# A change to a kernel

A Trainium2 kernel in raw Bass for eight cores. Each change is traced through the code before it is run; then its result is given, and at the end why.

## The inputs

From the reference program:

~~~python
kernel_name = 'mk_pixart_seq_d4_seqx_r4_17e43a'
~~~

The reference program's inputs, by name, type and shape, before any split over the cores:

~~~text
x: float32 [4, 512, 256]
cond_1024: float32 [4, 256]
ctx_1024: float32 [4, 64, 256]
L0_xcond_w_ada: float32 [256, 2304]
L0_xcond_b_ada: float32 [2304]
L0_xcond_w_qkv: float32 [256, 768]
L0_xcond_b_qkv: float32 [768]
L0_xcond_w_so: float32 [256, 256]
L0_xcond_b_so: float32 [256]
L0_xcond_w_q: float32 [256, 256]
L0_xcond_b_q: float32 [256]
L0_xcond_w_kv: float32 [256, 512]
L0_xcond_b_kv: float32 [512]
L0_xcond_w_co: float32 [256, 256]
L0_xcond_b_co: float32 [256]
L0_xcond_w_m1: float32 [256, 2048]
L0_xcond_b_m1: float32 [2048]
L0_xcond_w_m2: float32 [1024, 256]
L0_xcond_b_m2: float32 [256]
L1_xcond_Wq: float32 [256, 256]
L1_xcond_bq: float32 [256]
L1_xcond_Wkv: float32 [256, 512]
L1_xcond_bkv: float32 [512]
L1_xcond_Wp: float32 [256, 256]
L1_xcond_bp: float32 [256]
L1_xcond_Wss_q: float32 [256, 512]
L1_xcond_bss_q: float32 [512]
L1_xcond_Wss_kv: float32 [256, 512]
L1_xcond_bss_kv: float32 [512]
L2_xcond_W_mod: float32 [256, 1536]
L2_xcond_b_mod: float32 [1536]
L2_xcond_W_qkv: float32 [256, 768]
L2_xcond_b_qkv: float32 [768]
L2_xcond_W_proj: float32 [256, 256]
L2_xcond_b_proj: float32 [256]
L2_xcond_W_qc: float32 [256, 256]
L2_xcond_b_qc: float32 [256]
L2_xcond_W_kvc: float32 [256, 512]
L2_xcond_b_kvc: float32 [512]
L2_xcond_W_cproj: float32 [256, 256]
L2_xcond_b_cproj: float32 [256]
L2_xcond_W_mlp1: float32 [256, 1024]
L2_xcond_b_mlp1: float32 [1024]
L2_xcond_W_mlp2: float32 [1024, 256]
L2_xcond_b_mlp2: float32 [256]
L3_xcond_adaln_w: float32 [256, 1536]
L3_xcond_adaln_b: float32 [1536]
L3_xcond_qkv_w: float32 [256, 768]
L3_xcond_qkv_b: float32 [768]
L3_xcond_sa_proj_w: float32 [256, 256]
L3_xcond_sa_proj_b: float32 [256]
L3_xcond_q_w: float32 [256, 256]
L3_xcond_q_b: float32 [256]
L3_xcond_kv_w: float32 [256, 512]
L3_xcond_kv_b: float32 [512]
L3_xcond_ca_proj_w: float32 [256, 256]
L3_xcond_ca_proj_b: float32 [256]
L3_xcond_fc1_w: float32 [256, 1024]
L3_xcond_fc1_b: float32 [1024]
L3_xcond_fc2_w: float32 [1024, 256]
L3_xcond_fc2_b: float32 [256]
~~~

## The kernel

This version passes the check below. Parts that the changes do not touch are left out, as marked.

~~~python
from contextlib import ExitStack
import concourse.bass as bass
import concourse.mybir as mybir
F32 = mybir.dt.float32
F32R = mybir.dt.float32r
ALU = mybir.AluOpType
ACT = mybir.ActivationFunctionType
AX = mybir.AxisListType
P = 128
B, SEQ, C = 4, 512, 256
CORES = 8
HALVES = CORES // B
OWN = SEQ // HALVES
LC = 64
H, D = 16, 16
CH = C // P
LANES = 2
L = SEQ // LANES
TT = L // P
ST = SEQ // P
HC = H // CH
ROW_TILE = 32
ROW_TILES = P // ROW_TILE
HR = ROW_TILE // D
HID = 1024
MC = HID // P
SHIFT = 64
TOPK = 16
SCALE = D ** -0.5
PAD = 1024
BANK = PAD // 2
RP = 8
GROUPS, GH = 4, 4
RT = 4
RK = 4
SIDES = 2
PAIRS = GH // SIDES
SIDE = P // SIDES
STACK = 3 * D
MR = STACK + 2
LOWEST = -3.4028234e38
MODS = [("L0_xcond_w_ada", "L0_xcond_b_ada", 9), ("L1_xcond_Wss_q", "L1_xcond_bss_q", 2),
        ("L1_xcond_Wss_kv", "L1_xcond_bss_kv", 2), ("L2_xcond_W_mod", "L2_xcond_b_mod", 6),
        ("L3_xcond_adaln_w", "L3_xcond_adaln_b", 6)]
NMOD = sum(n for _, _, n in MODS)
SCALES = [1, 4, 7, 9, 11, 14, 17, 20, 23]
GATES = [2, 5, 8, 15, 18, 21, 24]
FIRST_MODS = 2
ROUND = 4
ROWS = P // ROUND
MOD_GROUPS = {"early": (FIRST_MODS, 9), "late": (9, NMOD)}
COLS = [("L0_xcond_b_qkv", 4), ("L0_xcond_b_q", 2), ("L0_xcond_b_kv", 2), ("L0_xcond_b_m1", 16),
# ... lines 53 to 55 left out
NCOL = sum(k for _, k in COLS)
SITES = [
# ... lines 58 to 80 left out
SELF, CROSS, MLP = ("win", "full"), ("topk", "cross"), ("swiglu", "gelu")
LOADS = {"win": (1, 1, 2), "full": (1, 1, 2), "topk": (2, 1, 2), "cross": (2, 1, 2), "swiglu": (1, 1, 1),
         "gelu": (1, 1, 1)}
KEYS = {"win": P, "full": SEQ, "topk": LC, "cross": LC}
ONE_LANE = ("self3", "cross3", "mlp3")
BY_TILE = ("cross0", "cross3", "mlp3")
def lanes(site):
    return range(1 if site["name"] in ONE_LANE else LANES)
BLOCKS_AT_ONCE = {"swiglu": 1, "gelu": 2}
DOWN = 4
def down_blocks(i):
    return range(i * MC // DOWN, (i + 1) * MC // DOWN)
def cuts(site):
    return TT if site["name"] in BY_TILE else 1
def rounds(group):
    lo, hi = MOD_GROUPS[group]
    return [range(v, min(v + ROUND, hi)) for v in range(lo, hi, ROUND)]
def round_of(v):
    return next((g, r) for g in MOD_GROUPS for r, vecs in enumerate(rounds(g)) if v in vecs)
def before_mods(group, r):
    every = [(g, i) for g in MOD_GROUPS for i in range(len(rounds(g)))]
    n = every.index((group, r))
    return rounds(every[n - 2][0])[every[n - 2][1]] if n >= 2 else ()
def mod_slot(group, r):
    return (r + (len(rounds("early")) if group == "late" else 0)) % 2
def packed_mods(vecs):
    return f"modulations{vecs[0]}_{vecs[-1]}"
def weight_pieces(site):
    up = CH * (2 * HID if site["kind"] == "swiglu" else HID)
    return [(a_, a_ + PAD) for lo, hi in ((0, up), (16 * C, 24 * C)) for a_ in range(lo, hi, PAD)]
def projected(si, lane):
    s = SITES[si]
    if s["kind"] in CROSS:
        return ("q",)
    return ("q", "k", "v") if lane in lanes(s) else ("k", "v")
TILED = ("win", "full", "topk")
BANKS = {"win": 1, "topk": 2, "cross": 1}
def banks_of(unit):
    si, u, t, part = unit
    n = BANKS[SITES[si]["kind"]]
    return [("scores", si, u, t, part * n + i) for i in range(n)]
def units(si, u):
    kind = SITES[si]["kind"]
    tiles = range(TT) if kind in TILED else range(1)
    return [(si, u, t, part) for t in tiles for part in range(ROW_TILES // BANKS[kind])]
def tiles_of(unit):
    si, u, t, _ = unit
    return [(si, u, t)] if SITES[si]["kind"] in TILED else [(si, u, z) for z in range(TT)]
def units_of(tile):
    return [unit for unit in units(*tile[:2]) if tile in tiles_of(unit)]
WARM_UP = (3, 9, 1)
def core_units(site):
    return [(u, g) for u in lanes(site) for g in range(GROUPS)]
def last_core_values(si):
    full = [sj for sj in range(si) if SITES[sj]["kind"] == "full"][-1:]
    return [("core values", sj, u, GROUPS - 1, ST - 1) for sj in full for u in lanes(SITES[sj])]
def site_number(name):
    return [s["name"] for s in SITES].index(name)
def last_mlp(si):
    return [s["name"] for s in SITES[:si] if s["kind"] in MLP][-1]
def last_user_of_weights(site):
    same = [s for s in SITES[:site_number(site["name"])] if (s["kind"] in MLP) == (site["kind"] in MLP)]
    back = 1 if site["kind"] in MLP else 2
    return same[-back] if len(same) >= back else None
COSTS = {
    "stats": (("vector", 0.45), ("pool", 0.85)), "norm": (("vector", 0.35),), "bias": (("pool", 1.3),),
    "bias gated": (("pool", 2.0),),
    "turn in": (("tensor", 0.45), ("scalar", 0.9)), "turn in plain": (("tensor", 0.45), ("scalar", 0.55)),
    "turn in mlp": (("tensor", 0.45), ("scalar", 1.8), ("vector", 0.65)),
    "q": (("tensor", 1.75), ("scalar", 0.75)), "q full": (("tensor", 1.75), ("scalar", 0.75), ("vector", 0.85)),
    "k": (("tensor", 1.75), ("scalar", 0.75)), "k full": (("tensor", 1.75), ("scalar", 0.75), ("vector", 0.85)),
    "v": (("tensor", 1.75), ("vector", 0.65)),
    "blocks 0": (("vector", 1.1),), "blocks 1": (("scalar", 1.65),),
    "raw": (("tensor", 0.9),), "raw topk": (("tensor", 0.5),), "scores": (("vector", 1.25),),
# ... lines 155 to 171 left out
    "mod columns": (("tensor", 0.25), ("scalar", 0.2), ("pool", 0.4)), "gate": (("tensor", 0.45), ("scalar", 0.28)),
    "selectors": (("pool", 4.5),), "gather": (("tensor", 0.47), ("scalar", 0.6)),
    "raw maxima": (("tensor", 0.24),), "maxima": (("vector", 0.61),),
    "maxima rows": (("vector", 0.3), ("tensor", 0.12), ("scalar", 0.25), ("sync", 0.9), ("DMA", 2.0)),
    "raw core": (("tensor", 0.24),), "core scores": (("scalar", 0.5),), "core values": (("tensor", 0.45),),
    "core o4": (("scalar", 0.3),), "core split": (("tensor", 0.25), ("vector", 0.4)),
    "back": (("tensor", 0.45), ("scalar", 0.5)),
}
def cut(cost):
    return tuple((engine, round(0.5 * us + 0.1, 2)) for engine, us in cost)
HAND_OVER = 0.2
TABLES = {"exp": "exp", "exp win": "exp", "exp topk": "exp", "core scores": "exp", "up swiglu": "silu", "up gelu": "gelu"}
TABLE_LOAD = 1.3
PAUSE, COLD = 2.0, 3.4
ARRIVAL = {"x0": 4.3, "x1": 8.5, "self0": 11, "early": 20, "context": 20, "cross0": 26, "mlp0": 38,
           "late0": 46, "late1": 48, "late2": 51, "late3": 54}
ENGINES = ("tensor", "scalar", "vector", "pool", "sync")
SLOTS = {"bank": 8, "pr": RP, "pT": RT, "o": 2, "rk": RK, "up": 2}
LANE_STAGES = ("stats", "norm", "bias", "turn in", "q", "k", "v", "blocks", "raw", "scores", "select", "shift", "exp",
               "probs", "values", "o4", "split", "output", "up", "down", "out", "back", "gather")
UNIT_STAGES = ("scores", "select", "shift", "exp", "probs", "values")
AHEAD = {"self0": (60.3, 58.3), "cross0": (20.7, 0.7), "mlp0": (-20, -40), "cross1": (140, 58.6),
         "self2": (-503.9, -126.3), "cross2": (-601.2, 343.5), "mlp2": (22.8, 118.3), "self3": (-104.6, 2.9),
         "mlp3": (0, 1163.4)}
AHEAD_BY_STAGE = {"mods": {"early": 60, "late": -900},
# ... lines 197 to 204 left out
AHEAD_OF_ALL = {"stats": 56.4, "norm": 44.7, "turn in": 80, "q": -7, "k": 180.6, "v": -3.5, "scores": 29.4,
# ... lines 206 to 208 left out
KEEP_BUSY = {("k", "self0", 0): 5, ("out", "cross0", 0, 0): 1, ("probs", "cross0", 0, 0, 2): 7, ("q", "cross0", 1): 3,
# ... lines 210 to 222 left out
EXTRA = 0.22
class Schedule:
    def __init__(self):
        self.parts, self.needs, self.takes, self.leaves, self.table = {}, {}, {}, {}, {}
    def add(self, stage, cost, needs=(), takes=(), leaves=(), at_last=()):
        self.parts[stage] = COSTS[cost] if isinstance(cost, str) else cost
        extra = EXTRA * KEEP_BUSY.get((stage[0], SITES[stage[1]]["name"], *stage[2:]), 0)
        if extra:
            self.parts[stage] = tuple((engine, us + extra * (engine == "tensor")) for engine, us in self.parts[stage])
        self.table[stage] = TABLES.get(cost)
        for k in range(len(self.parts[stage])):
            self.needs[stage, k] = list(needs) if k == 0 else [(stage, k - 1)]
            if k == len(self.parts[stage]) - 1:
                self.needs[stage, k] += at_last
            self.takes[stage, k] = [(pool, who) for pool, who, part in takes if part == k]
            self.leaves[stage, k] = [(pool, who) for pool, who, part in leaves if part % len(self.parts[stage]) == k]
    def cost(self, stage, k):
        return self.parts[stage][k][1]
    def run(self):
        for part, needs in self.needs.items():
            self.needs[part] = list(dict.fromkeys(n if isinstance(n[0], tuple) else (n, len(self.parts[n]) - 1)
                                                  for n in needs))
        after = {part: [] for part in self.needs}
        for part, needs in self.needs.items():
# ... lines 247 to 258 left out
        first = {}
# ... lines 260 to 273 left out
        self.slot, self.before, self.order = {}, {}, {e: [] for e in ENGINES}
# ... lines 275 to 319 left out
def program_order():
    plan = Schedule()
    add = plan.add
    loaded = {"self0", "cross0", "mlp0"}
    for si, s in enumerate(SITES):
# ... lines 325 to 352 left out
    for si, s in enumerate(SITES):
        name, kind = s["name"], s["kind"]
# ... lines 355 to 362 left out
        if gated and kind in KEYS:
            add(("gate weights", si), "gate weights", needs=[("load", si)] + gated)
        before = [sj for sj in range(si) if SITES[sj]["kind"] in CROSS][-1:] if kind in CROSS else []
        if kind in CROSS:
# ... lines 367 to 379 left out
        if kind in MLP:
# ... lines 381 to 386 left out
        for u in range(LANES):
# ... lines 388 to 417 left out
            for w in projected(si, u):
                needs = turned + [("load", si)]
                if kind == "full":
                    needs += [("probs", *unit) for v in range(LANES) for unit in units(1, v)]
                for z in range(cuts(s)):
                    who = (w, si, u) if cuts(s) == 1 else (w, si, u, z)
                    cost = f"{w} full" if kind == "full" and w != "v" else w
                    add(who, cost if cuts(s) == 1 else cut(COSTS[cost]),
                        needs=needs if cuts(s) == 1 else [turned[z], ("load", si)], takes=[("bank", who, 0)],
                        leaves=[("bank", who, -1)])
# ... lines 428 to 430 left out
                for c in range(CH):
                    add(("blocks", si, u, c), f"blocks {c}", needs=[("k", si, u)])
            for t in sorted({t for _, _, t, _ in units(si, u)}):
                asked = [("q", si, u)] if cuts(s) == 1 else [("q", si, u, t)]
                keys = [("blocks", si, u, c) for c in range(CH)] if kind == "win" else [("context keys", si)]
                add(("raw", si, u, t), "raw topk" if kind == "topk" else "raw", needs=asked + keys,
                    takes=[("bank", ("scores", si, u, t, part), 0) for part in range(ROW_TILES)])
# ... lines 438 to 458 left out
                    takes=[("bank", ("o", *tile), 0) for tile in tiles_of(unit)], leaves=[("pT", unit, 0)])
# ... lines 460 to 470 left out
        first_full = [r["kind"] for r in SITES].index("full")
        free = [("out", sj, u, t) for sj in range(si) if SITES[sj]["kind"] in MLP for u in range(LANES)
                for t in range(TT)][-ST:]
        if ("selectors", first_full) not in plan.parts:
            add(("selectors", si), "selectors", needs=free)
        for u in range(LANES):
            for w in projected(si, u)[:-1]:
                for g in range(GROUPS):
                    who = ("gather", si, u, w, g)
                    add(who, "gather", needs=[(w, si, u), ("selectors", first_full)] + free, takes=[("bank", who, 0)],
                        leaves=[("bank", who, 1)])
        previous = scored = None
        for n, (u, g) in enumerate(core_units(s)):
            for m in range(PAIRS * TT):
                raw, pair = ("raw maxima", si, u, g, m), [("maxima", si, u, g, r, m) for r in range(SIDES)]
                needs = [("gather", si, v, w, g) for v, w in [(u, "q"), *((v, "k") for v in range(LANES))]] + \
                    ([previous] if previous else [])
                if m == 0 and n >= 2:
                    needs.append(("maxima rows", si, *core_units(s)[n - 2]))
                previous = raw
                add(raw, "raw maxima", needs=needs, takes=[("bank", who, 0) for who in pair])
                for who in pair:
                    add(who, "maxima", needs=[raw], leaves=[("bank", who, 0)])
            who = ("maxima rows", si, u, g)
            add(who, "maxima rows", needs=[("maxima", si, u, g, r, m) for r in range(SIDES)
                                           for m in range(PAIRS * TT)] +
                ([("maxima rows", si, *core_units(s)[n - 1])] if n else []), takes=[("bank", who, 1)],
                leaves=[("bank", who, 2)])
            for kt in range(ST):
# ... lines 500 to 523 left out
    def __init__(self, sem, known, step=1):
        self.sem, self.known, self.step = sem, known or {}, step
        self.order = {}
    def mark(self, event):
        assert event not in self.order, event
        self.order[event] = len(self.order) + 1
        return self.step
    def at(self, event):
        return self.step * self.known.get(event, 1)
    def all_of(self, events):
        return max(self.at(event) for event in events)
    def so_far(self):
        return self.step * len(self.order)
def build(nc, a, out, known):
    plan = program_order()
    order, before = plan.order, plan.before
    ctx = ExitStack()
    with ctx:
        starts = {}
        def sb(name, shape):
            starts[name] = nc.sbuf_base
            return ctx.enter_context(nc.sbuf_tensor(name, shape, F32))
        def over(name, like, shape, dt=F32, skip=0):
            return nc.alloc_sbuf_tensor_at(name, shape, dt, offset=starts[like] + skip)
# ... lines 548 to 556 left out
        parts = {"q": q_parts, "k": k_parts}
        start, half_bytes = nc.sbuf_base, GROUPS * GH * SEQ * 4
        arena = sb("arena", [P, 2 * GROUPS * GH * SEQ])
        def in_arena(name, shape, dt, part, skip=0):
            return nc.alloc_sbuf_tensor_at(name, shape, dt, offset=start + part * half_bytes + skip)
# ... lines 562 to 568 left out
        Qs = in_arena("Qs", [P, GROUPS, LANES, PAIRS, L], F32R, 0)
        Ks = in_arena("Ks", [P, GROUPS, PAIRS, SEQ], F32R, 0, lane_bytes)
# ... lines 571 to 582 left out
        pT = sb("pT", [P, RT, BANK // P, P])
        O4 = sb("O4", [P, 2, BANK])
        wA = sb("wA", [P, 2, 8 * C])
        nm = sb("nm", [P, 2, SIDES, PAIRS * TT])
        nm_parts = sb("nm_parts", [P, 2, SIDES, 2, PAIRS * TT])
        nmT = sb("nmT", [2 * GH * TT, 2, P])
        wM = sb("wM", [P, 24 * C])
        rows = sb("rows", [P, 5, C])
# ... lines 591 to 616 left out
        pads = [ctx.enter_context(nc.psum_tensor(f"pad{i}", [P, PAD], F32)) for i in range(4)]
# ... lines 618 to 624 left out
        def signal(name, step=1):
            sem = ctx.enter_context(nc.semaphore(name))
            signals[name] = Signal(sem, known.get(name), step)
            return signals[name]
# ... lines 629 to 670 left out
        def column(name, i):
            return bcol[:, col_of[name] + i:col_of[name] + i + 1]
        def modulation(vec, c):
            return modT[:, vec * CH + c:vec * CH + c + 1]
        def mod_event(vec):
            if vec < FIRST_MODS:
                return vector, ("modulation", "first")
            return pool, ("modulation", *round_of(vec))
        def cols(bank, n):
            first = bank % 2 * BANK
            return pads[bank // 2][:, first:first + n * C].rearrange("p (a b) -> p a b", a=n)
        def whole(bank):
            return pads[bank // 2][:, bank % 2 * BANK:(bank % 2 + 1) * BANK]
        bank_of = {who: i for (pool, who), i in plan.slot.items() if pool == "bank"}
# ... lines 685 to 689 left out
        def pr_read(who):
            if who[0] != "core scores":
                return "turned probs", who
            _, sj, u, g, kt, _ = who
            return "core values", sj, u, g, kt
# ... lines 695 to 698 left out
            def load_lane(u):
                sp.dma_start(x[:, u], a["x"][u]) \
                    .then_inc(load_x[u].sem, load_x[u].mark("x"))
            def load_mods(dst, vecs, ld):
                sp.dma_start(dst, a[packed_mods(vecs)]).then_inc(ld.sem, ld.mark(vecs[0]))
# ... lines 704 to 711 left out
                def w(ld, dst, src):
                    sp.dma_start(dst, src).then_inc(ld.sem, ld.mark((s["name"], len(ld.order))))
                def row(ld, dst, src):
                    w(ld, dst, src.unsqueeze(0).broadcast_to([P, C]))
# ... lines 716 to 728 left out
            def load_mod_biases(group):
                ld = load_mod_bias[group]
                for r, vecs in enumerate(rounds(group)):
                    n = len(vecs)
                    sp.dma_start(mod_bias[group][0:n * ROWS, r, :],
                                 a["modulation_biases"][vecs[0] * C:(vecs[0] + n) * C].rearrange("(j c) -> j c", c=C)
                                 .unsqueeze(1).broadcast_to([n, ROWS, C])).then_inc(ld.sem, ld.mark((group, r)))
# ... lines 736 to 819 left out
                gp.wait_ge(lw.sem, lw.at((name, LOADS[s["kind"]][2] - 1)))
# ... lines 821 to 898 left out
        def _(act):
            act.wait_ge(vector.sem, vector.at("columns"))
            act.activation(condT[:, :, :], bcol[:, ncols - CH:ncols].unsqueeze(2).broadcast_to([P, CH, ROWS]),
                           ACT.Silu) \
                .then_inc(scalar.sem, scalar.mark("condition"))
            def modulate(dst, src, vecs, c, event):
                if vecs[1] is None:
                    i = act.activation(dst, src, ACT.Copy)
                else:
                    i = act.activation(dst, src, ACT.Identity, bias=modulation(vecs[2], c),
                                       scale=modulation(vecs[1], c))
                i.then_inc(scalar.sem, scalar.mark(event))
            for what, si, *k in order["scalar"]:
# ... lines 912 to 914 left out
                if what == "turn in":
                    u, z = k
                    ts = slice(z * L // cuts(s), (z + 1) * L // cuts(s))
                    src = cols(bank_of[what, si, u, z], CH)
                    act.wait_ge(tensor.sem, tensor.at(("turned", name, u, z)))
                    if s["ln"][1] is not None:
                        made_by, event = mod_event(max(s["ln"][1:]))
                        act.wait_ge(made_by.sem, made_by.at(event))
                    if kind in MLP:
                        for c in range(CH):
                            modulate(hH[:, u, c, ts], src[:, c, ts], s["ln"], c, ("h high", name, u, z, c))
                    for c in range(CH):
                        modulate(hT[:, u, c, ts], src[:, c, ts], s["ln"], c, ("h", name, u, z, c))
                if what in ("q", "k"):
                    u, z = k[0], k[1] if k[1:] else 0
                    ts = slice(z * L // cuts(s), (z + 1) * L // cuts(s))
                    src, first = cols(bank_of[what, si, *k], CH), CH if what == "k" else 0
                    act.wait_ge(tensor.sem, tensor.at((what, name, *k)))
                    for c in range(CH):
                        if kind == "full":
                            dst = parts[what][:, 0, c, u * L:(u + 1) * L].bitcast(F32R)
                            event = ("high", name, u, what, c)
                        else:
                            dst = (qT if what == "q" else kT)[:, u, c, ts]
                            event = (what, name, u, z, c)
                        act.activation(dst, src[:, c, ts], ACT.Identity,
                                       bias=column(s.get("bq") or s["bqkv"], first + c)) \
                            .then_inc(scalar.sem, scalar.mark(event))
                if what == "blocks":
# ... lines 944 to 949 left out
                if what == "context turn":
                    act.wait_ge(tensor.sem, tensor.at(("ctx turned", name)))
                    lnv = s["ctx_ln"] or (0, None, None)
                    if lnv[1] is not None:
# ... lines 954 to 1061 left out
                    act.wait_ge(tensor.sem, tensor.at(("gathered", name, u, w, g)))
# ... lines 1063 to 1068 left out
                    i.then_inc(scalar.sem, scalar.mark(("gathered", name, u, w, g)))
# ... lines 1070 to 1083 left out
        def _(dve):
            def mine(event):
                dve.wait_ge(vector.sem, vector.at(event))
# ... lines 1087 to 1124 left out
            for what, si, *k in order["vector"]:
# ... lines 1126 to 1139 left out
                if what == "norm":
                    u, t = k
                    dve.wait_ge(pool.sem, pool.at(("rstd", name, u, t)))
                    dve.tensor_scalar(hn[:, u, t, :], x[:, u, t, :], mv[:, u, t, 0:1], rstd[:, u, t:t + 1],
                                      ALU.subtract, ALU.mult).then_inc(vector.sem, vector.mark(("normed", name, u, t)))
                    if (si, u, t) == (0, 0, TT - 1):
                        dve.wait_ge(tensor.sem, tensor.at("first mods"))
# ... lines 1147 to 1152 left out
                if what == "turn in":
# ... lines 1154 to 1156 left out
                    dve.tensor_tensor(hL[:, u, :, ts], hT[:, u, :, ts], hH[:, u, :, ts].bitcast(F32), ALU.subtract) \
                        .then_inc(vector.sem, vector.mark(("h low", name, u, z)))
                if what in ("q", "k"):
                    u = k[0]
                    ts = slice(u * L, (u + 1) * L)
                    dve.wait_ge(scalar.sem, scalar.at(("high", name, u, what, CH - 1)))
                    for c in range(CH):
                        dve.scalar_tensor_tensor(
                            out=parts[what][:, 1, c, ts].bitcast(F32R), in0=cols(bank_of[what, si, u], CH)[:, c, :],
                            scalar=column(s["bqkv"], c + (CH if what == "k" else 0)),
                            in1=parts[what][:, 0, c, ts], op0=ALU.add, op1=ALU.subtract) \
                            .then_inc(vector.sem, vector.mark(("low", name, u, what, c)))
                if what == "v":
                    u = k[0]
                    dve.wait_ge(load_v[si].sem, load_v[si].at((name, 0)))
# ... lines 1172 to 1177 left out
                if what == "mods":
                    group, r = k
                    n = len(rounds(group)[r]) * ROWS
                    dve.wait_ge(load_mod_bias[group].sem,
                                load_mod_bias[group].at((group, len(rounds(group)) - 1)))
                    dve.wait_ge(tensor.sem, tensor.at(("mod rows", group, r)))
                    for v in before_mods(group, r):
                        if v in GATES:
                            dve.wait_ge(tensor.sem, tensor.at(("gate", v)))
                    dve.tensor_tensor(mod_row[0:n, mod_slot(group, r), :], whole(bank_of[what, si, *k])[0:n, 0:C],
                                      mod_bias[group][0:n, r, :], ALU.add) \
                        .then_inc(vector.sem, vector.mark(("mod rows", group, r)))
                if what == "blocks":
                    dve.wait_ge(pool.sem, pool.at("row mask"))
# ... lines 1192 to 1254 left out
                if what == "up":
# ... lines 1256 to 1259 left out
                    for j in range(BLOCKS_AT_ONCE[kind]):
# ... lines 1261 to 1272 left out
                        dve.tensor_copy(hid[u][:, m + j, :], src) \
                            .then_inc(vector.sem, vector.mark(("hidden high", name, u, m + j)))
                        mine(("hidden high", name, u, m + j))
                        dve.tensor_tensor(hid_low[u][:, m + j, :], src, hid[u][:, m + j, :].bitcast(F32),
                                          ALU.subtract).then_inc(vector.sem, vector.mark(("hidden", name, u, m + j)))
                if what == "out":
                    branch(s, si, *k)
                if what == "maxima":
                    u, g, r, m = k
                    n = core_units(s).index((u, g))
                    dve.wait_ge(tensor.sem, tensor.at(("maxima", name, u, g, r, m)))
                    dve.tensor_reduce(nm[:, n % 2, r, m:m + 1], whole(bank_of[what, si, u, g, r, m]), AX.X, ALU.max,
                                      negate=True).then_inc(vector.sem, vector.mark(("maxima", name, u, g, r, m)))
                if what == "maxima rows":
                    u, g = k
                    n = core_units(s).index((u, g))
                    if n >= 2:
                        dve.wait_ge(tensor.sem, tensor.at(("turn", name, *core_units(s)[n - 2])))
                    dve.wait_ge(vector.sem, vector.all_of(("maxima", name, u, g, r, m) for r in range(SIDES)
                                                           for m in range(PAIRS * TT)))
                    dve.tensor_copy(nm_parts[:, n % 2, :, 0, :].bitcast(F32R), nm[:, n % 2]) \
                        .then_inc(vector.sem, vector.mark(("max high", name, u, g)))
                    mine(("max high", name, u, g))
                    dve.tensor_tensor(nm_parts[:, n % 2, :, 1, :].bitcast(F32R), nm[:, n % 2],
                                      nm_parts[:, n % 2, :, 0, :], ALU.subtract) \
                        .then_inc(vector.sem, vector.mark(("max low", name, u, g)))
                if what == "core split":
                    u, g = k
# ... lines 1301 to 1313 left out
        def _(pe):
            mm = pe.matmul
            pe.wait_ge(pool.sem, pool.at("ident"))
            def keep_busy(bank, n):
                for _ in range(n):
                    mm(whole(bank)[:, 0:P], ident[:, :], ident[:, :], start=True, stop=True)
            keep_busy(0, WARM_UP[0])
            pe.wait_ge(load_columns.sem, load_columns.at("rows"))
# ... lines 1322 to 1337 left out
            def claim(banks_, drained_by):
                for held in dict.fromkeys(holder[b] for b in banks_):
                    if held:
                        pe.wait_ge(held[0].sem, held[0].at(held[1]))
                for b in banks_:
                    holder[b] = drained_by
                keep_busy(banks_[0], extra.pop() if extra else 0)
            for what, si, *k in order["tensor"]:
# ... lines 1346 to 1351 left out
                if what == "turn in":
# ... lines 1353 to 1357 left out
                        for c in range(CH):
                            i = pe.transpose(cols(b, CH)[:, c, t * P:(t + 1) * P], hn[:, u, t, c * P:(c + 1) * P],
                                             ident[:, :])
                    i.then_inc(tensor.sem, tensor.mark(("turned", name, u, z)))
                if what in ("q", "k", "v"):
                    u, b = k[0], bank_of[what, si, *k]
                    z = k[1] if k[1:] else 0
                    q_ts = slice(z * L // cuts(s), (z + 1) * L // cuts(s))
                    claim([b], (vector, ("v", name, u)) if what == "v" else
                          (vector, ("low", name, u, what, CH - 1)) if kind == "full" else
                          (scalar, (what, name, u, z, CH - 1)))
                    pe.wait_ge(load_in[si].sem, load_in[si].at((name, LOADS[kind][0] - 1)))
                    pe.wait_ge(scalar.sem, scalar.at(("h", name, u, z, CH - 1)))
                    if what == "v":
                        for t in range(TT):
                            for c in range(CH):
                                i = mm(cols(b, TT)[:, t, :], hT[:, u, c, t * P:(t + 1) * P],
                                       pl["qkv"][:, c, 2 * C:3 * C], start=(c == 0), stop=(c == CH - 1))
                    else:
                        weights = pl["q"] if kind in CROSS else pl["qkv"]
                        first = C if what == "k" else 0
                        for m in range(CH):
                            for c in range(CH):
                                i = mm(cols(b, CH)[:, m, q_ts], weights[:, c, first + m * P:first + (m + 1) * P],
                                       hT[:, u, c, q_ts], start=(c == 0), stop=(c == CH - 1))
                    i.then_inc(tensor.sem, tensor.mark((what, name, *k)))
                if what == "context turn":
                    b = whole(bank_of[what, si])
                    claim([bank_of[what, si]], (scalar, ("ctx", name, CH - 1)))
# ... lines 1387 to 1392 left out
                    for c in range(CH):
                        i = pe.transpose(b[:, c * P:(c + 1) * P], src[:, c * P:(c + 1) * P], ident[:, :])
                    i.then_inc(tensor.sem, tensor.mark(("ctx turned", name)))
                if what in ("context keys", "context values"):
                    b = whole(bank_of[what, si])
# ... lines 1398 to 1574 left out
                if what == "gate":
# ... lines 1576 to 1581 left out
                    mm(whole(b)[:, 0:C], spread[0:n, v - rounds(group)[r][0], :], mod_row[0:n, mod_slot(group, r), :],
                       start=True, stop=True).then_inc(tensor.sem, tensor.mark(("gate", v)))
                if what == "gather":
                    u, w, g = k
                    b, ts = bank_of[what, si, *k], slice(u * L, (u + 1) * L)
                    c, first = divmod(GH * g, HC)
                    claim([b], (scalar, ("gathered", name, u, w, g)))
                    pe.wait_ge(pool.sem, pool.all_of(("pick", *which, j) for which, copies in picks.items()
                                                     for j in copies))
                    pe.wait_ge(scalar.sem, scalar.at(("high", name, u, w, c)))
                    pe.wait_ge(vector.sem, vector.at(("low", name, u, w, c)))
                    for j in range(PAIRS):
                        hs = slice(first + SIDES * j, first + SIDES * (j + 1))
                        for low in range(2):
                            i = mm(cols(b, PAIRS)[:, j, :],
                                   pick[:, pick_of[w, low], hs].rearrange("p h r d -> p (h r d)"),
                                   parts[w][:, low, c, ts].bitcast(F32R), start=(low == 0), stop=(low == 1))
                    i.then_inc(tensor.sem, tensor.mark(("gathered", name, u, w, g)))
                if what == "raw maxima":
                    u, g, m = k
                    j, t = divmod(m, TT)
                    for r in range(SIDES):
                        claim([bank_of["maxima", si, u, g, r, m]], (vector, ("maxima", name, u, g, r, m)))
                    if m == 0:
                        pe.wait_ge(scalar.sem, scalar.all_of(
                            ("gathered", name, v, w, g) for v, w in [(u, "q"), *((v, "k") for v in range(LANES))]))
                    for r in range(SIDES):
                        rs_ = slice(r * SIDE, r * SIDE + STACK)
                        mm(whole(bank_of["maxima", si, u, g, r, m]), Qs[rs_, g, u, j, t * P:(t + 1) * P],
                           Ks[rs_, g, j, :], start=True, stop=True) \
                            .then_inc(tensor.sem, tensor.mark(("maxima", name, u, g, r, m)))
                if what == "maxima rows":
                    u, g = k
                    b = bank_of[what, si, u, g]
                    claim([b], (scalar, ("maxima turned", name, u, g)))
                    pe.wait_ge(vector.sem, vector.at(("max low", name, u, g)))
                    pe.transpose(whole(b)[0:2 * GH * TT, 0:P],
                                 nm_parts[:, core_units(s).index((u, g)) % 2].rearrange("p r s m -> p (r s m)"),
                                 ident[:, :]).then_inc(tensor.sem, tensor.mark(("turn", name, u, g)))
                if what == "raw core":
# ... lines 1622 to 1625 left out
                    if kt == 0:
                        pe.wait_ge(load_max[u][g].sem, load_max[u][g].at((name, SIDES - 1)))
                    for j in range(PAIRS):
                        for r in range(SIDES):
# ... lines 1630 to 1650 left out
def kernel(**inputs):
# ... lines 1652 to 1656 left out
    def rows_on_partitions(w):
        return np.ascontiguousarray(w.reshape(-1, P, w.shape[-1]).transpose(1, 0, 2))
    weights = [s[k] for s in SITES for k in ("wqkv", "wq", "wkv", "wo", "w1", "w2") if k in s]
    mod_weights = np.concatenate([arrays[w] for w, _, _ in MODS], axis=1)
    whole = {f"in_{k}": np.ascontiguousarray(v) for k, v in arrays.items()
             if k not in by_core and k not in weights and k not in [w for w, _, _ in MODS]}
# ... lines 1663 to 1672 left out
    for core in range(CORES):
# ... lines 1674 to 1676 left out
        rows = np.concatenate(blocks + [arrays["cond_1024"][b]]).reshape(-1, P)
        by_lane = np.ascontiguousarray(own_first.reshape(LANES, TT, P, C).transpose(0, 2, 1, 3))
        maps.append(dict(whole, in_x=by_lane, in_column_rows=rows,
                         in_ctx=np.ascontiguousarray(arrays["ctx_1024"][b])))
    def program(known):
        nc = bacc.Bacc("TRN2", target_bir_lowering=False, num_devices=1)
        a = {k[3:]: nc.dram_tensor(k, v.shape, F32, kind="ExternalInput").ap() for k, v in maps[0].items()}
        out = nc.dram_tensor("out", (OWN, C), F32, kind="ExternalOutput").ap()
        return nc, build(nc, a, out, known)
# ... lines 1686 to 1691 left out
~~~

## The check

Each version is built for the chip and then run in the instruction-level simulator with its race detector on. The run must end, and the outputs must be finite and agree with the reference within bounds. A version can fail by a data race, a semaphore race, a deadlock, NaN or inf, wrong values, a read of memory that it has not written, or a refusal by the build. The simulator fills memory that was never written with NaN and refuses most reads of bytes that still belong to an earlier tile.

## Change 1, to the kernel above

~~~diff
--- before.py
+++ after.py
@@ -128,7 +128,7 @@
     return [(si, u, t)] if SITES[si]["kind"] in TILED else [(si, u, z) for z in range(TT)]
 def units_of(tile):
     return [unit for unit in units(*tile[:2]) if tile in tiles_of(unit)]
-WARM_UP = (3, 9, 1)
+WARM_UP = (3, 11, 0)
 def core_units(site):
     return [(u, g) for u in lanes(site) for g in range(GROUPS)]
 def last_core_values(si):
@@ -172,7 +172,7 @@
     "mod columns": (("tensor", 0.25), ("scalar", 0.2), ("pool", 0.4)), "gate": (("tensor", 0.45), ("scalar", 0.28)),
     "selectors": (("pool", 4.5),), "gather": (("tensor", 0.47), ("scalar", 0.6)),
     "raw maxima": (("tensor", 0.24),), "maxima": (("vector", 0.61),),
-    "maxima rows": (("vector", 0.3), ("tensor", 0.12), ("scalar", 0.25), ("sync", 0.9), ("DMA", 2.0)),
+    "maxima rows": (("vector", 0.45), ("tensor", 0.12), ("scalar", 0.25), ("sync", 0.9), ("DMA", 2.0)),
     "raw core": (("tensor", 0.24),), "core scores": (("scalar", 0.5),), "core values": (("tensor", 0.45),),
     "core o4": (("scalar", 0.3),), "core split": (("tensor", 0.25), ("vector", 0.4)),
     "back": (("tensor", 0.45), ("scalar", 0.5)),
@@ -431,7 +431,7 @@
                 for c in range(CH):
                     add(("blocks", si, u, c), f"blocks {c}", needs=[("k", si, u)])
             for t in sorted({t for _, _, t, _ in units(si, u)}):
-                asked = [("q", si, u)] if cuts(s) == 1 else [("q", si, u, t)]
+                asked = [("q", si, u)] if cuts(s) == 1 else [("q", si, u, z) for z in ([t] if kind == "topk" else range(TT))]
                 keys = [("blocks", si, u, c) for c in range(CH)] if kind == "win" else [("context keys", si)]
                 add(("raw", si, u, t), "raw topk" if kind == "topk" else "raw", needs=asked + keys,
                     takes=[("bank", ("scores", si, u, t, part), 0) for part in range(ROW_TILES)])
@@ -479,21 +479,21 @@
                     who = ("gather", si, u, w, g)
                     add(who, "gather", needs=[(w, si, u), ("selectors", first_full)] + free, takes=[("bank", who, 0)],
                         leaves=[("bank", who, 1)])
-        previous = scored = None
+        previous, scored = [None] * LANES, None
         for n, (u, g) in enumerate(core_units(s)):
-            for m in range(PAIRS * TT):
+            for m in range(PAIRS * LANES):
                 raw, pair = ("raw maxima", si, u, g, m), [("maxima", si, u, g, r, m) for r in range(SIDES)]
-                needs = [("gather", si, v, w, g) for v, w in [(u, "q"), *((v, "k") for v in range(LANES))]] + \
-                    ([previous] if previous else [])
-                if m == 0 and n >= 2:
+                v = m % LANES
+                needs = [("gather", si, u, "q", g), ("gather", si, v, "k", g)] + ([previous[v]] if previous[v] else [])
+                if n >= 2:
                     needs.append(("maxima rows", si, *core_units(s)[n - 2]))
-                previous = raw
+                previous[v] = raw
                 add(raw, "raw maxima", needs=needs, takes=[("bank", who, 0) for who in pair])
                 for who in pair:
                     add(who, "maxima", needs=[raw], leaves=[("bank", who, 0)])
             who = ("maxima rows", si, u, g)
             add(who, "maxima rows", needs=[("maxima", si, u, g, r, m) for r in range(SIDES)
-                                           for m in range(PAIRS * TT)] +
+                                           for m in range(PAIRS * LANES)] +
                 ([("maxima rows", si, *core_units(s)[n - 1])] if n else []), takes=[("bank", who, 1)],
                 leaves=[("bank", who, 2)])
             for kt in range(ST):
@@ -583,7 +583,7 @@
         pT = sb("pT", [P, RT, BANK // P, P])
         O4 = sb("O4", [P, 2, BANK])
         wA = sb("wA", [P, 2, 8 * C])
-        nm = sb("nm", [P, 2, SIDES, PAIRS * TT])
+        nm = sb("nm", [P, 2, LANES, SIDES, PAIRS * TT])
         nm_parts = sb("nm_parts", [P, 2, SIDES, 2, PAIRS * TT])
         nmT = sb("nmT", [2 * GH * TT, 2, P])
         wM = sb("wM", [P, 24 * C])
@@ -916,21 +916,22 @@
                     u, z = k
                     ts = slice(z * L // cuts(s), (z + 1) * L // cuts(s))
                     src = cols(bank_of[what, si, u, z], CH)
-                    act.wait_ge(tensor.sem, tensor.at(("turned", name, u, z)))
                     if s["ln"][1] is not None:
                         made_by, event = mod_event(max(s["ln"][1:]))
                         act.wait_ge(made_by.sem, made_by.at(event))
                     if kind in MLP:
                         for c in range(CH):
+                            act.wait_ge(tensor.sem, tensor.at(("turned", name, u, z, c)))
                             modulate(hH[:, u, c, ts], src[:, c, ts], s["ln"], c, ("h high", name, u, z, c))
                     for c in range(CH):
+                        act.wait_ge(tensor.sem, tensor.at(("turned", name, u, z, c)))
                         modulate(hT[:, u, c, ts], src[:, c, ts], s["ln"], c, ("h", name, u, z, c))
                 if what in ("q", "k"):
                     u, z = k[0], k[1] if k[1:] else 0
                     ts = slice(z * L // cuts(s), (z + 1) * L // cuts(s))
                     src, first = cols(bank_of[what, si, *k], CH), CH if what == "k" else 0
-                    act.wait_ge(tensor.sem, tensor.at((what, name, *k)))
                     for c in range(CH):
+                        act.wait_ge(tensor.sem, tensor.at(("projected", what, name, *k, c)))
                         if kind == "full":
                             dst = parts[what][:, 0, c, u * L:(u + 1) * L].bitcast(F32R)
                             event = ("high", name, u, what, c)
@@ -1159,8 +1160,8 @@
                 if what in ("q", "k"):
                     u = k[0]
                     ts = slice(u * L, (u + 1) * L)
-                    dve.wait_ge(scalar.sem, scalar.at(("high", name, u, what, CH - 1)))
                     for c in range(CH):
+                        dve.wait_ge(scalar.sem, scalar.at(("high", name, u, what, c)))
                         dve.scalar_tensor_tensor(
                             out=parts[what][:, 1, c, ts].bitcast(F32R), in0=cols(bank_of[what, si, u], CH)[:, c, :],
                             scalar=column(s["bqkv"], c + (CH if what == "k" else 0)),
@@ -1281,19 +1282,25 @@
                     u, g, r, m = k
                     n = core_units(s).index((u, g))
                     dve.wait_ge(tensor.sem, tensor.at(("maxima", name, u, g, r, m)))
-                    dve.tensor_reduce(nm[:, n % 2, r, m:m + 1], whole(bank_of[what, si, u, g, r, m]), AX.X, ALU.max,
-                                      negate=True).then_inc(vector.sem, vector.mark(("maxima", name, u, g, r, m)))
+                    j, v = divmod(m, LANES)
+                    dve.tensor_reduce(nm[:, n % 2, v, r, j * TT:(j + 1) * TT],
+                                      whole(bank_of[what, si, u, g, r, m]).rearrange("p (t k) -> p t k", t=TT),
+                                      AX.X, ALU.max, negate=True) \
+                        .then_inc(vector.sem, vector.mark(("maxima", name, u, g, r, m)))
                 if what == "maxima rows":
                     u, g = k
                     n = core_units(s).index((u, g))
                     if n >= 2:
                         dve.wait_ge(tensor.sem, tensor.at(("turn", name, *core_units(s)[n - 2])))
                     dve.wait_ge(vector.sem, vector.all_of(("maxima", name, u, g, r, m) for r in range(SIDES)
-                                                           for m in range(PAIRS * TT)))
-                    dve.tensor_copy(nm_parts[:, n % 2, :, 0, :].bitcast(F32R), nm[:, n % 2]) \
+                                                           for m in range(PAIRS * LANES)))
+                    dve.tensor_tensor(nm[:, n % 2, 0], nm[:, n % 2, 0], nm[:, n % 2, 1], ALU.min) \
+                        .then_inc(vector.sem, vector.mark(("max of lanes", name, u, g)))
+                    mine(("max of lanes", name, u, g))
+                    dve.tensor_copy(nm_parts[:, n % 2, :, 0, :].bitcast(F32R), nm[:, n % 2, 0]) \
                         .then_inc(vector.sem, vector.mark(("max high", name, u, g)))
                     mine(("max high", name, u, g))
-                    dve.tensor_tensor(nm_parts[:, n % 2, :, 1, :].bitcast(F32R), nm[:, n % 2],
+                    dve.tensor_tensor(nm_parts[:, n % 2, :, 1, :].bitcast(F32R), nm[:, n % 2, 0],
                                       nm_parts[:, n % 2, :, 0, :], ALU.subtract) \
                         .then_inc(vector.sem, vector.mark(("max low", name, u, g)))
                 if what == "core split":
@@ -1358,7 +1365,8 @@
                         for c in range(CH):
                             i = pe.transpose(cols(b, CH)[:, c, t * P:(t + 1) * P], hn[:, u, t, c * P:(c + 1) * P],
                                              ident[:, :])
-                    i.then_inc(tensor.sem, tensor.mark(("turned", name, u, z)))
+                            if t == (z + 1) * TT // cuts(s) - 1:
+                                i.then_inc(tensor.sem, tensor.mark(("turned", name, u, z, c)))
                 if what in ("q", "k", "v"):
                     u, b = k[0], bank_of[what, si, *k]
                     z = k[1] if k[1:] else 0
@@ -1367,10 +1375,10 @@
                           (vector, ("low", name, u, what, CH - 1)) if kind == "full" else
                           (scalar, (what, name, u, z, CH - 1)))
                     pe.wait_ge(load_in[si].sem, load_in[si].at((name, LOADS[kind][0] - 1)))
-                    pe.wait_ge(scalar.sem, scalar.at(("h", name, u, z, CH - 1)))
                     if what == "v":
                         for t in range(TT):
                             for c in range(CH):
+                                pe.wait_ge(scalar.sem, scalar.at(("h", name, u, z, c)))
                                 i = mm(cols(b, TT)[:, t, :], hT[:, u, c, t * P:(t + 1) * P],
                                        pl["qkv"][:, c, 2 * C:3 * C], start=(c == 0), stop=(c == CH - 1))
                     else:
@@ -1378,9 +1386,13 @@
                         first = C if what == "k" else 0
                         for m in range(CH):
                             for c in range(CH):
+                                pe.wait_ge(scalar.sem, scalar.at(("h", name, u, z, c)))
                                 i = mm(cols(b, CH)[:, m, q_ts], weights[:, c, first + m * P:first + (m + 1) * P],
                                        hT[:, u, c, q_ts], start=(c == 0), stop=(c == CH - 1))
-                    i.then_inc(tensor.sem, tensor.mark((what, name, *k)))
+                            if m < CH - 1:
+                                i.then_inc(tensor.sem, tensor.mark(("projected", what, name, *k, m)))
+                    i.then_inc(tensor.sem, tensor.mark((what, name, *k) if what == "v" else
+                                                       ("projected", what, name, *k, CH - 1)))
                 if what == "context turn":
                     b = whole(bank_of[what, si])
                     claim([bank_of[what, si]], (scalar, ("ctx", name, CH - 1)))
@@ -1599,17 +1611,19 @@
                     i.then_inc(tensor.sem, tensor.mark(("gathered", name, u, w, g)))
                 if what == "raw maxima":
                     u, g, m = k
-                    j, t = divmod(m, TT)
+                    j, v = divmod(m, LANES)
                     for r in range(SIDES):
                         claim([bank_of["maxima", si, u, g, r, m]], (vector, ("maxima", name, u, g, r, m)))
-                    if m == 0:
-                        pe.wait_ge(scalar.sem, scalar.all_of(
-                            ("gathered", name, v, w, g) for v, w in [(u, "q"), *((v, "k") for v in range(LANES))]))
-                    for r in range(SIDES):
-                        rs_ = slice(r * SIDE, r * SIDE + STACK)
-                        mm(whole(bank_of["maxima", si, u, g, r, m]), Qs[rs_, g, u, j, t * P:(t + 1) * P],
-                           Ks[rs_, g, j, :], start=True, stop=True) \
-                            .then_inc(tensor.sem, tensor.mark(("maxima", name, u, g, r, m)))
+                    pe.wait_ge(scalar.sem, scalar.at(("gathered", name, u, "q", g)))
+                    pe.wait_ge(scalar.sem, scalar.at(("gathered", name, v, "k", g)))
+                    for t in range(TT):
+                        for r in range(SIDES):
+                            rs_ = slice(r * SIDE, r * SIDE + STACK)
+                            i = mm(cols(bank_of["maxima", si, u, g, r, m], TT)[:, t, :],
+                                   Qs[rs_, g, u, j, t * P:(t + 1) * P], Ks[rs_, g, j, v * L:(v + 1) * L],
+                                   start=True, stop=True)
+                            if t == TT - 1:
+                                i.then_inc(tensor.sem, tensor.mark(("maxima", name, u, g, r, m)))
                 if what == "maxima rows":
                     u, g = k
                     b = bank_of[what, si, u, g]
~~~

### Trace

1. Hunks in order.
- `WARM_UP` becomes (3, 11, 0), a count of dummy matmuls. The "maxima rows" cost changes in the planner only.
- `asked`: a raw stage of a cut, non-topk site now needs every q tile in the plan.
- Plan loop of the full site: m runs over `PAIRS * LANES`, with one chain per key lane.
- `nm` gains a LANES axis.
- Scalar "turn in" and "q"/"k": waits become one per c, on `("turned", ..., c)` and `("projected", ..., c)`.
- Vector "q"/"k": the wait on `("high", ..., CH - 1)` becomes a wait per c.
- Vector "maxima" and "maxima rows": a two-row reduce, then a min over lanes.
- Tensor "turn in", "q"/"k"/"v" and "raw maxima": finer increments and waits.

2. Constants: C = 256, L = 256, TT = 2, LANES = 2, PAIRS = 2, SIDES = 2, CH = 2. `PAIRS * LANES` = 4 = `PAIRS * TT`, so stage counts are unchanged. `nm` grows from 64 to 128 bytes per partition. With `WARM_UP[2]` = 0, `keep_busy` runs zero times if that entry is passed to it; its use is in lines left out. The printed use is `keep_busy(0, WARM_UP[0])`, still 3.

3. Maxima values. For m = 0, `divmod(0, 2)` gives j = 0, v = 0; m = 1 gives j = 0, v = 1; m = 3 gives j = 1, v = 1. PE writes `cols(..., TT)[:, t, :]`, 256 columns for each t, from `Ks[rs_, g, j, v * L:(v + 1) * L]`. The reduce reads [P, 2, 256] and writes `nm[:, n % 2, v, r, j * TT:(j + 1) * TT]`, shape [P, 2]. Column j*TT + t equals the old m. With `negate=True` each entry is a negated maximum, so `ALU.min` over lanes is the negated maximum of both. Values agree.

4. Does the second `start=True` in one bank spoil the first t? The Trainium skill's PSUM page says the flag clears written bits, not data. Each product is complete in one matmul, so nothing accumulates later. The two sides r use row tiles at partitions 0 and 64 and two separately taken banks, so no two row tiles share a bank. The increment is on t = 1 of each r, and matmuls complete in program order.

5. Is `nm` overwritten too early? For n = 2, m = 0, the plan needs `("maxima rows", si, *core_units(s)[n - 2])`, now asked at every m because m = 1 no longer follows m = 0. PE thus passes its wait for "max low" of n = 0 before the raw matmuls of n = 2, and the reduce waits on those. Closed. Inside "maxima rows", the wait over all eight "maxima" events comes before the min, and `mine(("max of lanes", ...))` precedes the copy. The in-place min names the same elements in and out. The `turn` wait still protects `nm_parts`.

6. Are the key reads of raw maxima ready? m = 0 waits for q of u and k of lane 0; m = 1 waits for k of lane 1, and v matches the columns read. Closed by `("gathered", name, v, "k", g)`.

7. Event names. `at` uses `known.get(event, 1)`, so a wait left on an old name would become a wait for 1. The old names are `("turned", name, u, z)` and `("q"/"k", name, ...)` on tensor. The printed scalar readers are moved to the new names. `("v", ...)` keeps its name. Scalar's own `(what, name, u, z, c)` is unchanged, so `claim` still matches. Any other user would be in left-out lines, `load_weights` among them, and is not judged. Marks are unique: c is appended in "turned", and m or CH - 1 in "projected".

8. Deadlock? PE projection waits for `("h", ..., c)`; scalar h c waits for turned c, incremented by PE earlier in its order. At m = 0, c = 0, then c = 1, both waits are met by the turn-in stage that the plan puts before. The widened `asked` only adds plan edges. No cycle appears.

9. Scalar "turn in" against PE. `cols(b, CH)` is 2 × 256 fp32 = 2 KiB, one whole bank; c = 0 is columns 0–255 and c = 1 is columns 256–511. With cuts 1 PE runs (t0,c0), (t0,c1), (t1,c0) with its increment, then (t1,c1) with its increment. Scalar now waits for `("turned", name, u, z, 0)` and at once reads `src[:, 0, ts]`. What keeps transpose (t1,c1) from writing that bank meanwhile? Before, the wait on the increment after the last transpose did. Now nothing on PE waits for scalar between the two, and scalar's wait for c = 1 comes only after its c = 0 read has been issued. Bytes are disjoint, but bank and all four partition quadrants are the same.

10. The same in projection. PE does m = 0, c = 0 and 1, increments `("projected", what, name, *k, 0)`, then writes m = 1 into columns 256–511 of the bank. Scalar waits only for m = 0 and reads columns 0–255. The h waits at m = 1 were already satisfied at m = 0, so PE does not pause: the two matmuls of m = 1 run just when ACT starts on m = 0. The overlap is what the finer wait is for.

11. Vector at the full site. `dve.wait_ge(scalar.sem, scalar.at(("high", name, u, what, c)))` at c = 0 lets DVE read `cols(...)[:, 0, :]` while ACT reads c = 1 of the same bank. Nothing orders ACT's c = 1 read with DVE's c = 0 read. The old wait on `CH - 1` put DVE after both ACT reads.

12. Do disjoint columns clear this? The PSUM page says that any pairing among a TensorE write and ScalarE or VectorE accesses on one bank and quadrant collides, disjoint columns included, read against read too. It asks for guards by bank and quadrant, not by address. All 128 partitions are used on both sides, so no quadrant separates them. Byte-wise there is no hazard: each c is read after its own last write, and `claim` still frees the bank only after the last reader.

13. Weighing. The maxima rewrite holds up in values and ordering. The fault found is PE writing one half of a bank while ACT reads the other, first met at the first site's turn-in, repeated in every q and k projection, with an ACT/DVE pair at the full site. It is a bank conflict that no semaphore orders, and the check counts bank conflicts among its races. The remaining doubt is whether the detector compares banks or only bytes; bytes alone would let it pass. The forecast is a data race by bank conflict.

Verdict before the run: it fails with a data race (chance of passing: 40 in 100).

### Result

The version failed with a data race.

~~~text
PsumBankConflict: PSUM bank conflict (core 0): Activation READ(pad0) and the earlier PE WRITE(pad0) both use PSUM bank 0, partitions 0-31, and nothing orders them: the earlier instruction is PE instruction #27 and engine Activation is only synchronized with PE instructions through #26.
Prior Instruction I-3423 :  PE Matmult out=[dt.float32@pad0_set+384:[[1024, 128], [1, 128]]] in=[dt.float32@ident_set:[[128, 128], [1, 128]], dt.float32@ht_set+384:[[1024, 128], [1, 128]]] start_tensor_calc=True stop_tensor_calc=True is_transpose=True tile_size=(128, 128) tile_position=(0, 0)  update:S[tensor_filled]++1
Current Instruction I-593 : ACT Activation wait:S[tensor_filled]>=3 out=[dt.float32@hT_set:[[1024, 128], [1, 256]]] in=[dt.float32@pad0_set:[[1024, 128], [1, 256]], dt.float32@modT_set:[[50, 128], [1, 1]], dt.float32@modT_set+2:[[50, 128], [1, 1]], 0] func=ActivationFunctionType.Identity  update:S[scalar_wrote]++1
~~~

## Trying a fix

Steps 9 to 12 found it. PE #27 at pad0+384 is transpose (t1,c1), written at column 256 + 128; `S[tensor_filled]>=3` orders I-593 only through #26, (t1,c0). Both use bank 0. The `projected` waits and the ACT/DVE `high` wait repeat the slip, so each reader must wait for `CH - 1`.

~~~diff
--- before.py
+++ after.py
@@ -920,10 +920,9 @@
                         made_by, event = mod_event(max(s["ln"][1:]))
                         act.wait_ge(made_by.sem, made_by.at(event))
+                    act.wait_ge(tensor.sem, tensor.at(("turned", name, u, z, CH - 1)))
                     if kind in MLP:
                         for c in range(CH):
-                            act.wait_ge(tensor.sem, tensor.at(("turned", name, u, z, c)))
                             modulate(hH[:, u, c, ts], src[:, c, ts], s["ln"], c, ("h high", name, u, z, c))
                     for c in range(CH):
-                        act.wait_ge(tensor.sem, tensor.at(("turned", name, u, z, c)))
                         modulate(hT[:, u, c, ts], src[:, c, ts], s["ln"], c, ("h", name, u, z, c))
                 if what in ("q", "k"):
@@ -931,6 +930,6 @@
                     ts = slice(z * L // cuts(s), (z + 1) * L // cuts(s))
                     src, first = cols(bank_of[what, si, *k], CH), CH if what == "k" else 0
+                    act.wait_ge(tensor.sem, tensor.at(("projected", what, name, *k, CH - 1)))
                     for c in range(CH):
-                        act.wait_ge(tensor.sem, tensor.at(("projected", what, name, *k, c)))
                         if kind == "full":
                             dst = parts[what][:, 0, c, u * L:(u + 1) * L].bitcast(F32R)
@@ -1161,6 +1160,6 @@
                     u = k[0]
                     ts = slice(u * L, (u + 1) * L)
+                    dve.wait_ge(scalar.sem, scalar.at(("high", name, u, what, CH - 1)))
                     for c in range(CH):
-                        dve.wait_ge(scalar.sem, scalar.at(("high", name, u, what, c)))
                         dve.scalar_tensor_tensor(
                             out=parts[what][:, 1, c, ts].bitcast(F32R), in0=cols(bank_of[what, si, u], CH)[:, c, :],
~~~

ACT now starts on a turn-in or projection bank after PE's last write there, and DVE starts after ACT's last read. PE's per-block `h` waits read SBUF and write a separately claimed bank, so they can stay, as can the maxima rewrite. The awaited increments come earlier in the plan, so no new cycle is expected. The remaining risk is a left-out line that still waits on an old tensor event name, or a later fault that the first one hid. Chance of passing: 82 in 100.

The patched version passed the check.

The run confirms that the full-bank waits cure the bank conflict in the simulator; the patched version was not run on a chip. It does not test the `projected` and `high` hunks alone. Given up are scalar's early read of the first half in turn-in and projection, and DVE's overlap with scalar at the full site. The `turned` and `projected` increments for c = 0 stay, with no printed waiter. PE's per-block `h` waits and the maxima rewrite stay too.

## Why change 1 failed

The deciding rule is on the PSUM page of the Trainium skill: two engines are kept apart by bank and quadrant, not by address. Before the change, one wait after PE's last write of the bank protected scalar's reads, and DVE waited for scalar's last read. A chip is exposed too when the accesses overlap in time: the page measures such pairs as colliding, with wrong read data and an error status. This kernel on a chip: not run.

The trace in hindsight. Steps 9 and 12 decided it and hold: the first finds the half-bank read that no wait separates from PE's last transpose, the second the rule that disjoint columns do not help. Step 9's order of transposes rests partly on left-out loop lines; the message agrees with it.

The open doubt of step 13, whether the detector compares banks or only bytes, is settled: it reports a bank conflict on disjoint columns.

Steps 10 and 11 name further pairs that the failing run did not reach. The patched version orders them as well, so its pass does not show what either would have done alone. It leaves the maxima rewrite of steps 3 to 6 as it was, and the run passed with it. The left-out users of old event names, which step 7 could not judge, caused no failure in that run.

To carry over. When one increment per PSUM bank is split into one per half so that a reader can start early, check whether the producer or any other engine may still read or write the other half of that bank in the same quadrant. Disjoint columns do not make such a pair safe, and two reads by different engines count as well.
